# A change to a kernel

A Trainium2 kernel in Tile for eight cores. Each change is traced through the code before it is run; then its result is given, and at the end why.

## The inputs

From the reference program:

~~~python
kernel_name = 'mk_flamingo_gated_d1_seqx_r8_34ac9a'
~~~

The reference program's inputs, by name, type and shape, before any split over the cores:

~~~text
x: bfloat16 [16, 128, 256]
ctx_2048: bfloat16 [16, 128, 256]
g_xattn: bfloat16 [1]
g_ffn: bfloat16 [1]
L0_xattn_ssm_kernel: bfloat16 [16, 256]
L0_xattn_D: bfloat16 [16]
L0_ffn_w_norm: bfloat16 [256]
L0_ffn_w_router: bfloat16 [256, 32]
L0_ffn_w_gate: bfloat16 [32, 256, 176]
L0_ffn_w_up: bfloat16 [32, 256, 176]
L0_ffn_w_down: bfloat16 [32, 176, 256]
L0_ffn_sw_gate: bfloat16 [256, 704]
L0_ffn_sw_up: bfloat16 [256, 704]
L0_ffn_sw_down: bfloat16 [704, 256]
L0_ffn_w_shared_gate: bfloat16 [256, 1]
~~~

## The kernel

This version passes the check below.

~~~python
from concourse import mybir, bass
from concourse.masks import make_identity
BF = mybir.dt.bfloat16
F32 = mybir.dt.float32
F16 = mybir.dt.float16
U16 = mybir.dt.uint16
ALU = mybir.AluOpType
ACT = mybir.ActivationFunctionType
ALL = ("core_a", "core_b", "hbm")
FT = [(0, 128), (128, 128), (256, 128), (384, 128), (512, 128), (640, 64)]
def bc(a, dim, n):
    shp = list(a.shape)
    shp[dim] = n
    return a.broadcast_to(shp)
def input_shard_spec():
    return {
        "x": (None, ALL, None),
        "ctx_2048": (None, ALL, None),
        "L0_xattn_ssm_kernel": (ALL, None),
        "L0_xattn_D": (ALL,),
        "L0_ffn_w_gate": (ALL, None, None),
        "L0_ffn_w_up": (ALL, None, None),
        "L0_ffn_w_down": (ALL, None, None),
    }
def kernel(tc, ins, outs):
    nc = tc.nc
    out = outs[0]
    G = [list(range(8))]
    pid = nc.partition_id()
    def kernel(sb, cp, psum_mm, psum_tr, psum_acc, every, mall, wall, yall, fin):
        v, s, g, te, sy = nc.vector, nc.scalar, nc.gpsimd, nc.tensor, nc.sync
        def T(shape, dt=BF, name=None, pool=sb):
            return pool.tile(shape, dt, name=name)
        def mm(name="mm"):
            return psum_mm.tile([128, 512], F32, name=name, tag="mm")
        def tr(shape, dt, name="tr"):
            return psum_tr.tile(shape, dt, name=name, tag="tr")
        def acc(name="acc"):
            return psum_acc.tile([128, 512], F32, name=name, tag="acc")
        rows = lambda a, t: a[:, :, :].rearrange("b r l -> (b r) l")[t * 128:(t + 1) * 128, :]
        rows2 = lambda a: a[:, :, :].rearrange("b r l -> (b r) l").rearrange("(t p) l -> p t l", t=2)
        kp = nc.dram_tensor("kp", [2, 384], BF)
        ka = kp.ap()
        ctx_sb = T([128, 2, 256], name="ctx_sb")
        x_sb = T([128, 2, 256], name="x_sb")
        wz = T([128, 512], name="wz")
        Dsb = T([128, 2], name="Dsb")
        gg = T([128, 2], name="gg")
        Tk = T([128, 2, 256], name="Tk")
        wr = T([128, 2, 33], name="wr")
        wn = T([128, 2], name="wn")
        swg = T([128, 2, 704], name="swg")
        swu = T([128, 2, 704], name="swu")
        swd = T([128, 6, 256], name="swd")
        wg = T([128, 4, 2, 176], name="wg")
        wu = T([128, 4, 2, 176], name="wu")
        wd = T([88, 4, 2, 256], name="wd")
        dum = T([128, 2], F32, name="dum")
        sy.dma_start(out=ctx_sb[:], in_=rows2(ins["ctx_2048"]))
        s.dma_start(out=ka[:, 128:384], in_=ins["L0_xattn_ssm_kernel"][:, :])
        zer = T([2, 128], name="zer")
        v.memset(zer[:], 0.0)
        sy.dma_start(out=ka[:, 0:128], in_=zer[:])
        sy.dma_start(out=x_sb[:], in_=rows2(ins["x"]))
        sy.dma_start(out=Dsb[:], in_=bc(ins["L0_xattn_D"][:].unsqueeze(0), 0, 128))
        sy.dma_start(out=gg[:, 0:1], in_=bc(ins["g_xattn"][:].unsqueeze(0), 0, 128))
        sy.dma_start(out=gg[:, 1:2], in_=bc(ins["g_ffn"][:].unsqueeze(0), 0, 128))
        sy.dma_start(out=Tk[:], in_=bass.AP(tensor=ka.tensor, offset=ka.offset + 1, ap=[[1, 128], [384, 2], [1, 256]]))
        sy.dma_start(out=wr[:, :, 0:32], in_=ins["L0_ffn_w_router"][:, :].rearrange("(k p) e -> p k e", k=2))
        sy.dma_start(out=wr[:, :, 32:33], in_=ins["L0_ffn_w_shared_gate"][:, :].rearrange("(k p) e -> p k e", k=2))
        sy.dma_start(out=wn[:], in_=ins["L0_ffn_w_norm"][:].rearrange("(k p) -> p k", k=2))
        sy.dma_start(out=swg[:], in_=ins["L0_ffn_sw_gate"][:, :].rearrange("(k p) f -> p k f", k=2))
        sy.dma_start(out=swu[:], in_=ins["L0_ffn_sw_up"][:, :].rearrange("(k p) f -> p k f", k=2))
        sd = ins["L0_ffn_sw_down"]
        sy.dma_start(out=swd[:, 0:5, :], in_=sd[0:640, :].rearrange("(k p) d -> p k d", k=5))
        sy.dma_start(out=swd[0:64, 5, :], in_=sd[640:704, :])
        sy.dma_start(out=wg[:], in_=ins["L0_ffn_w_gate"][:, :, :].rearrange("e (k p) f -> p e k f", k=2))
        sy.dma_start(out=wu[:], in_=ins["L0_ffn_w_up"][:, :, :].rearrange("e (k p) f -> p e k f", k=2))
        sy.dma_start(out=wd[:], in_=ins["L0_ffn_w_down"][:, :, :].rearrange("e (k p) d -> p e k d", k=2))
        v.memset(dum[:], 0.0)
        v.memset(wz[:], 0.0)
        s.activation(dum[:], dum[:], ACT.Tanh)
        ident = T([128, 128], name="ident")
        make_identity(nc, ident[:])
        id32 = T([128, 128], F32, name="id32")
        id16 = T([128, 128], F16, name="id16")
        mhalf = T([128, 2], F32, name="mhalf")
        ones = T([128, 128], name="ones")
        SB = T([128, 128], name="SB")
        LT = T([128, 128], name="LT")
        TR = T([128, 128], name="TR")
        LE = T([128, 128], name="LE")
        anti = T([128, 128], name="anti")
        av32 = T([128, 128], F32, name="av32")
        v3 = lambda a: a[:].rearrange("p (b r) -> p b r", b=8)
        sel = lambda o, i, pat, base, cm: g.affine_select(out=o, in_=i, pattern=pat, compare_op=ALU.is_ge, fill=0.0, base=base, channel_multiplier=cm)
        v.memset(ones[:], 1.0)
        v.memset(av32[:], 1.0 / 256)
        v.memset(anti[:], 0.0)
        v.memset(mhalf[:], -0.5)
        v.tensor_copy(id32[:], ident[:])
        v.tensor_copy(id16[:], ident[:])
        g.affine_select(out=anti[:], in_=anti[:], compare_op=ALU.not_equal, fill=1.0, base=-127, pattern=[[1, 128]], channel_multiplier=1)
        rst = T([128, 8, 8], name="rst")
        v.memset(rst[:], 1.0)
        v.memset(rst[:, :, 0:1], 0.0)
        ftab = T([128, 15], name="ftab")
        v.memset(ftab[:], 0.0)
        v.memset(ftab[:, 0:7], 1.0)
        flag = T([128, 8], name="flag")
        def warm(n):
            w = mm("wps")
            for i in range(n):
                te.matmul(w[:], wz[:, 0:128], wz[:], start=True, stop=True)
        warm(4)
        tg = T([128, 2], F32, name="tg")
        crev = [T([128, 256], name=f"crev{t}") for t in range(2)]
        pk = [tr([128, 256], BF, "kT") for t in range(2)]
        kT2 = [T([128, 2, 16, 16], name=f"kT2_{t}") for t in range(2)]
        ka2 = [T([128, 2, 16, 16], name=f"ka_{t}") for t in range(2)]
        kb2 = [T([128, 2, 16, 16], name=f"kb_{t}") for t in range(2)]
        for t in range(2):
            c0 = ctx_sb[:, t, 127:128]
            rv = bass.AP(tensor=c0.tensor, offset=c0.offset, ap=[list(c0.ap[0]), [128, 2], [-1, 128]])
            v.tensor_copy(crev[t][:].rearrange("p (a c) -> p a c", a=2), rv)
            for lb in range(2):
                te.transpose(pk[t][:, lb * 128:(lb + 1) * 128], crev[t][:, lb * 128:(lb + 1) * 128], ident[:])
            src = bc(pk[t][:].rearrange("p (b j) -> p b j", j=8).unsqueeze(2), 2, 2)
            s.activation(kT2[t][:].rearrange("p l b (u j) -> p (l b) u j", u=2), src, ACT.Copy, scale=0.25)
        warm(15)
        s.activation(tg[:], gg[:], ACT.Tanh)
        st = T([128, 2, 6], F32, name="st")
        mv = T([128, 2, 2], F32, name="mv")
        rt = T([128, 2], F32, name="rt")
        def split(t):
            v.tensor_scalar(ka2[t][:].bitcast(U16), kT2[t][:].bitcast(U16), 0xFFE0, None, ALU.bitwise_and)
            v.tensor_tensor(kb2[t][:], kT2[t][:], ka2[t][:], ALU.subtract)
        AD = T([128, 2, 128], F16, name="AD")
        for h in range(2):
            g.tensor_scalar(AD[:, h, :], anti[:], Dsb[:, h:h + 1], None, ALU.mult)
        v.bn_stats(st[:, 0, :], x_sb[:, 0, :])
        split(0)
        v.bn_stats(st[:, 1, :], x_sb[:, 1, :])
        for t in range(2):
            v.bn_aggr(mv[:, t, :], st[:, t, :])
        v.tensor_scalar(rt[:], mv[:, :, 1], 1e-5, None, ALU.add)
        g.tensor_tensor(rt[:], rt[:], mhalf[:], ALU.pow)
        kv = [[[T([128, 16, 8, 8], F16, name=f"kv{t}{lb}{w}") for w in range(2)] for lb in range(2)] for t in range(2)]
        def mkkv(eng, t, lb, w):
            in0 = bc(kT2[t][:, lb, :, 0:8].unsqueeze(2), 2, 8)
            b0 = (ka2, kb2)[w][t][:, lb, :, 0:8]
            in1 = bass.AP(tensor=b0.tensor, offset=b0.offset, ap=[list(b0.ap[0]), [16, 16], [1, 8], [1, 8]])
            eng.tensor_tensor(kv[t][lb][w][:], in0, in1, ALU.mult)
        TA = T([128, 2, 128], F16, name="TA")
        q = [T([128, 256], F32, name=f"q{t}") for t in range(2)]
        qT2 = [T([128, 2, 16, 16], F32, name=f"qT2_{t}") for t in range(2)]
        pq = [None, None]
        def mkq(t):
            s.activation(q[t][:], x_sb[:, t, :], ACT.Identity, scale=rt[:, t:t + 1], bias=qb[:, t:t + 1])
            pq[t] = tr([128, 256], F32, "qT")
            for lb in range(2):
                te.transpose(pq[t][:, lb * 128:(lb + 1) * 128], q[t][:, lb * 128:(lb + 1) * 128], id32[:])
            src = bc(pq[t][:].rearrange("p (b j) -> p b j", j=8).unsqueeze(2), 2, 2)
            s.copy(qT2[t][:].rearrange("p l b (u j) -> p (l b) u j", u=2), src)
        qb = T([128, 2], F32, name="qb")
        wnf = T([128, 2], F32, name="wnf")
        mkkv(v, 0, 0, 0)
        v.tensor_scalar(rt[:], rt[:], tg[:, 0:1], 16.0, ALU.mult, ALU.mult)
        v.scalar_tensor_tensor(qb[:], mv[:, :, 0], -1.0, rt[:], ALU.mult, ALU.mult)
        mkkv(v, 0, 0, 1)
        v.tensor_tensor(TA[:], Tk[:, :, 0:128], AD[:], ALU.add)
        mkq(0)
        split(1)
        mkkv(g, 1, 0, 1)
        mkkv(g, 1, 1, 1)
        mkkv(v, 0, 1, 0)
        mkkv(v, 0, 1, 1)
        v.tensor_scalar(wnf[:], wn[:], (1 + 1e-6) ** -0.5, None, ALU.mult)
        x1 = [acc(f"x1_{t}") for t in range(2)]
        prod = [[T([128, 8, 128], F32, name=f"prod{t}{lo}") for lo in range(2)] for t in range(2)]
        pad = [[T([128, 4, 128], F32, name=f"pad{t}{lo}") for lo in range(2)] for t in range(2)]
        def conv(t, lo, h):
            C = mm("C")
            kvh = lambda lb, w: kv[t][lb][w][:].rearrange("p (b h) d j -> p b h (d j)", h=2)[:, :, h, :]
            Cv = C[:].rearrange("p (b c) -> p b c", b=8)
            terms = [(TA[:, h, :], lo, w) for w in range(2)]
            if lo == 1:
                terms = [(Tk[:, h, 128:256], 0, w) for w in range(2)] + terms
            for i, (st_, lb, w) in enumerate(terms):
                te.matmul(Cv, st_, kvh(lb, w), start=(i == 0), stop=(i == len(terms) - 1))
            b0 = qT2[t][:, lo, h, 0:8]
            qv = bass.AP(tensor=b0.tensor, offset=b0.offset, ap=[list(b0.ap[0]), [32, 8], [1, 8], [1, 8]])
            pv = prod[t][lo][:].rearrange("p d (b h j) -> p b h d j", b=8, h=2)[:, :, h]
            v.tensor_tensor(pv, C[:].rearrange("p (b d j) -> p b d j", b=8, d=8), qv, ALU.mult)
            hv = lambda a: a.rearrange("p d (b h j) -> p d b h j", b=8, h=2)[:, :, :, h]
            eng = v if (t == 1 and lo == 1 and h == 1) else g
            eng.tensor_tensor(hv(pad[t][lo][:]), hv(prod[t][lo][:, 0:4]), hv(prod[t][lo][:, 4:8]), ALU.add)
        def dsum(t, lo):
            if lo == 0:
                te.matmul(x1[t][:, 0:256], ident[:], x_sb[:, t, :], start=True, stop=False)
            for d in range(4):
                te.matmul(x1[t][:, lo * 128:(lo + 1) * 128], pad[t][lo][:, d, :], id32[:], start=False, stop=(d == 3 and lo == 1))
        wr32 = T([128, 2, 33], F32, name="wr32")
        wrc = T([128, 2, 33], F32, name="wrc")
        conv(0, 0, 0)
        conv(0, 0, 1)
        mkq(1)
        for k in range(2):
            s.activation(wr32[:, k, :], wr[:, k, :], ACT.Copy, scale=wnf[:, k:k + 1])
        conv(0, 1, 0)
        conv(0, 1, 1)
        wm = tr([128, 512], F32, "wm")
        for k in range(2):
            te.matmul(wm[:, 0:33], av32[:], wr32[:, k, :], start=(k == 0), stop=(k == 1))
        sel(v3(LT), v3(ones), [[16, 8], [0, 16]], -1, -1)
        sel(v3(LE), v3(ones), [[16, 8], [0, 16]], 15, -1)
        g.tensor_tensor(SB[:], LE[:], LT[:], ALU.subtract)
        sel(TR[:], SB[:], [[1, 128]], -1, -1)
        dsum(0, 0)
        mkkv(v, 1, 0, 0)
        conv(1, 0, 0)
        conv(1, 0, 1)
        dsum(0, 1)
        v.tensor_tensor(wrc[:], wr32[:], bc(wm[:, 0:33].unsqueeze(1), 1, 2), ALU.subtract)
        mkkv(v, 1, 1, 0)
        v.tensor_copy(flag[:], ftab[:, bass.ds(7 - pid, 8)])
        conv(1, 1, 0)
        conv(1, 1, 1)
        x1s = [T([128, 256], F32, name=f"x1s{t}") for t in range(2)]
        xT = [T([128, 256], F32, name=f"xT{t}") for t in range(2)]
        lg = [None, None]
        st2 = T([128, 2, 6], F32, name="st2")
        mv2 = T([128, 2, 2], F32, name="mv2")
        rr = [T([128, 1], F32, name=f"rr{t}") for t in range(2)]
        xh = T([128, 2, 256], F16, name="xh")
        m8 = [T([128, 8], F32, name=f"m8_{t}") for t in range(2)]
        nm = [T([128, 1], F32, name=f"nm{t}") for t in range(2)]
        mask = T([128, 2, 32], name="mask")
        rp = T([128, 2, 32], F32, name="rp")
        lgs = [T([128, 33], F32, name=f"lgs{t}") for t in range(2)]
        def xtrans(t):
            s.copy(x1s[t][:], x1[t][:, 0:256])
            pt = tr([128, 256], F32, "xT")
            for k in range(2):
                te.transpose(pt[:, k * 128:(k + 1) * 128], x1s[t][:, k * 128:(k + 1) * 128], id32[:])
            s.copy(xT[t][:], pt[:])
        def logits(t):
            lg[t] = mm("lg")
            for k in range(2):
                te.matmul(lg[t][:, 0:33], xT[t][:, k * 128:(k + 1) * 128], wrc[:, k, :], start=(k == 0), stop=(k == 1))
        def stats(t):
            v.bn_stats(st2[:, t, :], x1[t][:, 0:256])
            v.bn_aggr(mv2[:, t, :], st2[:, t, :])
            v.tensor_scalar(rr[t][:], mv2[:, t, 1:2], 1e-11 / (1 + 1e-6), None, ALU.add)
            g.tensor_tensor(rr[t][:], rr[t][:], mhalf[:, 0:1], ALU.pow)
        def topk(t):
            l32 = lg[t][:, 0:32]
            v.max(m8[t][:], l32)
            v.tensor_scalar(nm[t][:], m8[t][:, 0:1], -1.0, None, ALU.mult)
            v.memset(m8[t][:, 4:8], 3.0e38)
            v.match_replace(rp[:, t, :], m8[t][:], l32, 3.2e38)
            v.tensor_scalar(mask[:, t, :], rp[:, t, :], 3.1e38, None, ALU.is_ge)
        def norm(t):
            v.tensor_scalar(xh[:, t, :], x1s[t][:], mv2[:, t, 0:1], rr[t][:, 0:1], ALU.subtract, ALU.mult)
        ex = T([128, 2, 32], F32, name="ex")
        es = T([128, 2], F32, name="es")
        gs = T([128, 2], F32, name="gs")
        wt = T([128, 2, 32], F16, name="wt")
        px = tr([128, 2, 2, 128], F16, "xnT")
        xnT = T([128, 2, 2, 128], F16, name="xnT")
        def expo(t):
            v.tensor_copy(lgs[t][:], lg[t][:, 0:33])
            v.tensor_tensor(nm[t][:], nm[t][:], rr[t][:], ALU.mult)
            s.activation(ex[:, t, :], lgs[t][:, 0:32], ACT.Exp, scale=rr[t][:, 0:1], bias=nm[t][:, 0:1], accum_out=es[:, t:t + 1])
        def xntr(t):
            for k in range(2):
                te.transpose(px[:, k, t, :], xh[:, t, k * 128:(k + 1) * 128], id16[:])
        xtrans(0)
        stats(0)
        dsum(1, 0)
        dsum(1, 1)
        logits(0)
        topk(0)
        xtrans(1)
        norm(0)
        expo(0)
        stats(1)
        logits(1)
        warm(3)
        xntr(0)
        topk(1)
        incm = cp.remote_dma_broadcast_einops(mall[:], mask[:].rearrange("p t e -> p (t e)"), remote_sem=cp.sems[1], repeat="R p f -> S p R f")
        norm(1)
        incx = cp.remote_dma_broadcast_einops(every[:], xh[:].rearrange("p t l -> p (t l)"), remote_sem=cp.sems[0], repeat="R p f -> S p R f")
        iota16 = T([128, 128, 16], name="iota16")
        g.iota(iota16[:], pattern=[[1, 128], [0, 16]], base=1, channel_multiplier=0, allow_small_or_imprecise_dtypes=True)
        iop = T([128, 1], F32, name="iop")
        g.iota(iop[:], pattern=[[0, 1]], base=1, channel_multiplier=1, allow_small_or_imprecise_dtypes=True)
        cp.wait_inc(cp.sems[0], incx, acquire=[every[:]])
        cp.wait_inc(cp.sems[1], incm, acquire=[mall[:]])
        xntr(1)
        warm(2)
        v.tensor_scalar(xnT[:, 0], px[:, 0], wnf[:, 0:1], None, ALU.mult)
        s.activation(xnT[:, 1], px[:, 1], ACT.Copy, scale=wnf[:, 1:2])
        expo(1)
        s.activation(dum[:], dum[:], ACT.Silu)
        hs = T([128, 6, 256], name="hs")
        gu = [None] * 6
        def up(fi):
            f0, fs = FT[fi]
            gu[fi] = mm("gu")
            for w, (wt_, o) in enumerate(((swg, 0), (swu, 256))):
                for k in range(2):
                    te.matmul(gu[fi][0:fs, o:o + 256], wt_[:, k, f0:f0 + fs], xnT[:, k].rearrange("p t c -> p (t c)"), start=(k == 0), stop=(k == 1))
        def act(fi):
            f0, fs = FT[fi]
            sg = sb.tile([128, 256], BF, name="sg", tag="sg", bufs=2)
            s.activation(sg[0:fs, :], gu[fi][0:fs, 0:256], ACT.Silu)
            v.tensor_tensor(hs[0:fs, fi, :], gu[fi][0:fs, 256:512], sg[0:fs, :], ALU.mult)
        M2 = T([128, 8, 8], name="M2")
        I2 = T([128, 8, 8], name="I2")
        mf = T([128, 8, 64], name="mf")
        mv4 = mall[:].rearrange("p R (t e) -> p t e R", t=2)
        v.tensor_copy(M2[:].rearrange("p (t e) R -> p t e R", t=2), mv4[:, :, bass.ds(pid * 4, 4), :])
        v.tensor_tensor_scan(I2[:].rearrange("p a b -> p (a b)"), rst[:].rearrange("p a b -> p (a b)"), M2[:].rearrange("p a b -> p (a b)"), 0.0, ALU.mult, ALU.add)
        v.tensor_tensor(mf[:], mall[:], bc(flag[:].unsqueeze(2), 2, 64), ALU.mult)
        up(0)
        pp = tr([128, 512], F32, "pp")
        pos = pp[:, 0:64].rearrange("p (a R) -> p a R", R=8)
        te.matmul(pos, LT[:], bc(I2[:, :, 7:8], 2, 8), start=True, stop=False)
        te.matmul(pos[:, :, 1:8], SB[:], I2[:, :, 0:7], start=False, stop=False)
        te.matmul(pos[:, 4:8, :], ones[:], bc(I2[:, 0:4, 7:8], 2, 8), start=False, stop=False)
        te.matmul(pos, TR[:], M2[:], start=False, stop=True)
        posx = T([128, 16, 4], name="posx")
        v.scalar_tensor_tensor(posx[:].rearrange("p (R t) e -> p t e R", t=2), pos.rearrange("p (t e) R -> p t e R", t=2), 1.0, M2[:].rearrange("p (t e) R -> p t e R", t=2), ALU.add, ALU.mult)
        po = tr([128, 512], F32, "po")
        for R in range(8):
            te.matmul(po[:, 0:64], LT[:], mall[:, R, :], start=(R == 0), stop=False)
        for R in range(8):
            te.matmul(po[:, 0:64], SB[:], mf[:, R, :], start=False, stop=False)
        te.matmul(po[:, 0:64], TR[:], mask[:].rearrange("p t e -> p (t e)"), start=False, stop=False)
        for R in range(8):
            te.matmul(po[:, 32:64], ones[:], mall[:, R, 0:32], start=False, stop=(R == 7))
        up(1)
        Pt = {}
        xe_ps = [None, None]
        xeT = [T([128, 2, 2, 128], F16, name=f"xeT{ep}") for ep in range(2)]
        def mkP(ep, hf):
            Pt[ep, hf] = P = T([128, 128, 8, 2], name=f"P{ep}{hf}")
            in0 = bc(posx[:, hf * 8:(hf + 1) * 8, ep * 2:ep * 2 + 2].unsqueeze(1), 1, 128)
            v.tensor_tensor(P[:], in0, iota16[:].rearrange("p s (a e) -> p s a e", e=2), ALU.is_equal)
        def gather(ep, hf):
            if hf == 0:
                xe_ps[ep] = mm(f"xe{ep}")
            for i in range(8):
                R, t = hf * 4 + i // 2, i % 2
                for k in range(2):
                    te.matmul(xe_ps[ep][:, k * 256:(k + 1) * 256].rearrange("p (s e) -> p s e", e=2), every[:, R, t * 256 + k * 128:t * 256 + (k + 1) * 128], Pt[ep, hf][:, :, i, :], start=(hf == 0 and i == 0 and k == 0), stop=(hf == 1 and i == 7 and k == 1))
        def xevac(ep):
            s.activation(xeT[ep][:, 0], xe_ps[ep][:, 0:256].rearrange("p (s e) -> p e s", e=2), ACT.Copy, scale=wnf[:, 0:1])
            v.tensor_scalar(xeT[ep][:, 1], xe_ps[ep][:, 256:512].rearrange("p (s e) -> p e s", e=2), wnf[:, 1:2], None, ALU.mult)
        mkP(0, 0)
        poso = T([128, 64], name="poso")
        v.scalar_tensor_tensor(poso[:], po[:, 0:64], 1.0, mask[:].rearrange("p t e -> p (t e)"), ALU.add, ALU.mult)
        poT_ps = tr([64, 128], BF, "poT")
        te.transpose(poT_ps[:], poso[:], ident[:])
        poT = T([64, 128], name="poT")
        act(0)
        v.tensor_copy(poT[:], poT_ps[:])
        pd = nc.dram_tensor("pd", [4, 8, 2, 128], BF)
        pda = pd.ap()
        for t in range(2):
            sy.dma_start(out=pda[:, :, t, :].rearrange("e R k -> R e k"), in_=poT[t * 32:(t + 1) * 32, :])
        posB = [T([128, 8, 2, 128], name=f"posB{e}") for e in range(4)]
        for e in range(4):
            sy.dma_start(out=posB[e][:].rearrange("p R t k -> p (R t k)"), in_=bass.AP(tensor=pda.tensor, offset=pda.offset + e * 2048, ap=[[0, 128], [1, 2048]]))
        mkP(0, 1)
        gather(0, 0)
        up(2)
        act(1)
        v.reciprocal(es[:], es[:])
        v.tensor_scalar(es[:], es[:], tg[:, 1:2], None, ALU.mult)
        for t in range(2):
            v.tensor_scalar(wt[:, t, :], ex[:, t, :], es[:, t:t + 1], None, ALU.mult)
        incw = cp.remote_dma_broadcast_einops(wall[:], wt[:].rearrange("p t e -> p (t e)"), remote_sem=cp.sems[8], repeat="R p f -> S p R f")
        cp.wait_inc(cp.sems[8], incw, acquire=[wall[:]])
        gather(0, 1)
        mkP(1, 0)
        up(3)
        act(2)
        W2 = T([128, 8, 2, 4], F16, name="W2")
        xevac(0)
        mkP(1, 1)
        v.tensor_copy(W2[:], wall[:].rearrange("p R (t e) -> p R t e", t=2)[:, :, :, bass.ds(pid * 4, 4)])
        act(3)
        gather(1, 0)
        ws = T([128, 4], F32, name="ws")
        wsp = [None, None]
        def slotw(ep):
            wsp[ep] = tr([128, 512], F32, "wsp")
            for hf in range(2):
                for i in range(8):
                    R, t = hf * 4 + i // 2, i % 2
                    for e in range(2):
                        te.matmul(wsp[ep][:, e:e + 1], Pt[ep, hf][:, :, i, e], W2[:, R, t, ep * 2 + e:ep * 2 + e + 1], start=(hf == 0 and i == 0 and e == 0), stop=(hf == 1 and i == 7 and e == 1))
        y = [T([128, 256], name=f"y{e}") for e in range(4)]
        incy = [None] * 4
        gue = [None] * 4
        he = [None] * 4
        shp = [acc(f"shp{t}") for t in range(2)]
        def sdown(t):
            for fi, (f0, fs) in enumerate(FT):
                te.matmul(shp[t][:, 0:256], hs[0:fs, fi, t * 128:(t + 1) * 128], swd[0:fs, fi, :], start=(fi == 0), stop=(fi == 5))
        def eup(e):
            gue[e] = mm("gue")
            for w, wt_ in enumerate((wg, wu)):
                for ft in range(2):
                    for k in range(2):
                        o = (w * 2 + ft) * 128
                        te.matmul(gue[e][0:88, o:o + 128], wt_[:, e, k, ft * 88:(ft + 1) * 88], xeT[e // 2][:, k, e % 2, :], start=(k == 0), stop=(k == 1))
        def eact(e):
            sge = sb.tile([88, 256], BF, name="sge", tag="sge", bufs=2)
            he[e] = sb.tile([88, 256], BF, name="he", tag="he", bufs=2)
            s.activation(sge[:], gue[e][0:88, 0:256], ACT.Silu)
            v.tensor_tensor(he[e][:], gue[e][0:88, 256:512], sge[:], ALU.mult)
        def edown(e):
            yp = mm("yp")
            for ft in range(2):
                te.matmul(yp[:, 0:256], he[e][:, ft * 128:(ft + 1) * 128], wd[:, e, ft, :], start=(ft == 0), stop=(ft == 1))
            s.activation(y[e][:], yp[:, 0:256], ACT.Copy, scale=ws[:, e:e + 1])
            incy[e] = cp.remote_dma_broadcast_einops(yall[e][:], y[e][:], remote_sem=cp.sems[2 + e], repeat="R p f -> S p R f")
            cp.wait_inc(cp.sems[2 + e], incy[e], acquire=[yall[e][:]])
        PT = [T([128, 8, 2, 128], name=f"PT{e}") for e in range(4)]
        def mkPT(e):
            v.tensor_scalar(PT[e][:], posB[e][:], iop[:, 0:1], None, ALU.is_equal)
        op = [None, None]
        def combine(e, t):
            for R in range(8):
                te.matmul(op[t][:, 0:256], PT[e][:, R, t, :], yall[e][:, R, :], start=(e == 0 and R == 0), stop=(e == 3 and R == 7))
        slotw(0)
        eup(0)
        eact(0)
        v.tensor_copy(ws[:, 0:2], wsp[0][:, 0:2])
        eup(1)
        eact(1)
        gather(1, 1)
        edown(0)
        edown(1)
        up(4)
        xevac(1)
        act(4)
        slotw(1)
        up(5)
        eup(2)
        act(5)
        eact(2)
        v.tensor_copy(ws[:, 2:4], wsp[1][:, 0:2])
        eup(3)
        eact(3)
        mkPT(0)
        sdown(0)
        edown(2)
        sdown(1)
        edown(3)
        mkPT(1)
        r1 = T([128, 2], F32, name="r1")
        b1 = T([128, 2], F32, name="b1")
        b2 = T([128, 2], F32, name="b2")
        gl = T([128, 2], F32, name="gl")
        base = [T([128, 256], F32, name=f"base{t}") for t in range(2)]
        g.tensor_scalar(r1[:], mv2[:, :, 1], 1e-5, None, ALU.add)
        g.tensor_tensor(r1[:], r1[:], mhalf[:], ALU.pow)
        g.tensor_scalar(b1[:], r1[:], tg[:, 1:2], None, ALU.mult)
        g.tensor_tensor(b2[:], b1[:], mv2[:, :, 0], ALU.mult)
        g.tensor_scalar(b2[:], b2[:], -1.0, None, ALU.mult)
        g.tensor_scalar(b1[:], b1[:], 1.0, None, ALU.add)
        for t in range(2):
            g.tensor_scalar(gl[:, t:t + 1], lgs[t][:, 32:33], rr[t][:, 0:1], None, ALU.mult)
        s.activation(gs[:], gl[:], ACT.Tanh, scale=0.5)
        g.tensor_scalar(gs[:], gs[:], 0.5, 0.5, ALU.mult, ALU.add)
        g.tensor_scalar(gs[:], gs[:], tg[:, 1:2], None, ALU.mult)
        for t in range(2):
            s.activation(base[t][:], x1s[t][:], ACT.Identity, scale=b1[:, t:t + 1], bias=b2[:, t:t + 1])
        mkPT(2)
        mkPT(3)
        for t in range(2):
            v.scalar_tensor_tensor(base[t][:], shp[t][:, 0:256], gs[:, t:t + 1], base[t][:], ALU.mult, ALU.add)
        op = [acc(f"op{t}") for t in range(2)]
        for e in range(4):
            for t in range(2):
                combine(e, t)
        res = [T([128, 256], name=f"res{t}") for t in range(2)]
        incf = []
        for t in range(2):
            v.tensor_tensor(res[t][:], op[t][:, 0:256], base[t][:], ALU.add)
            incf.append(cp.remote_dma_broadcast_einops(fin[t][:], res[t][:], remote_sem=cp.sems[6 + t], repeat="R (b r) l -> S (R r) b l", sizes={"b": 8, "r": 16}))
        for t in range(2):
            cp.wait_inc(cp.sems[6 + t], incf[t], acquire=[fin[t][:]])
            sy.dma_start(out=out[t * 8:(t + 1) * 8, :, :].rearrange("b p l -> p b l"), in_=fin[t][:])
    with tc.sbuf_pool(name="sb", bufs=1) as sb, tc.psum_pool(name="pmm", bufs=4) as psum_mm, tc.psum_pool(name="ptr", bufs=2) as psum_tr, tc.psum_pool(name="pacc", bufs=2) as psum_acc:
        every = sb.tile([128, 8, 512], F16, name="every")
        mall = sb.tile([128, 8, 64], BF, name="mall")
        wall = sb.tile([128, 8, 64], F16, name="wall")
        yall = [sb.tile([128, 8, 256], BF, name=f"yall{e}") for e in range(4)]
        fin = [sb.tile([128, 8, 256], BF, name=f"fin{t}") for t in range(2)]
        with tc.collective(replica_groups=G, shared_outs=[every[:], mall[:], wall[:]] + [a[:] for a in yall] + [a[:] for a in fin], sems=9) as cp:
            with tc.manual_schedule():
                kernel(sb, cp, psum_mm, psum_tr, psum_acc, every, mall, wall, yall, fin)
~~~

## The check

Each version is built for the chip and then run in the instruction-level simulator with its race detector on. The run must end, and the outputs must be finite and agree with the reference within bounds. A version can fail by a data race, a semaphore race, a deadlock, NaN or inf, wrong values, a read of memory that it has not written, or a refusal by the build. The simulator fills memory that was never written with NaN and refuses most reads of bytes that still belong to an earlier tile. Tile gives a tile its slot at its first write; tiles of one tag take their slots in the order in which the code first writes them, while other ready work may be reordered; a deadlock over slots is found when the kernel is built.

## Change 1, to the kernel above

~~~diff
--- before.py
+++ after.py
@@ -27,7 +27,7 @@
     out = outs[0]
     G = [list(range(8))]
     pid = nc.partition_id()
-    def kernel(sb, cp, psum_mm, psum_tr, psum_acc, every, mall, wall, yall, fin):
+    def kernel(sb, cp, psum_mm, psum_tr, psum_acc, every, mall, yall, fin):
         v, s, g, te, sy = nc.vector, nc.scalar, nc.gpsimd, nc.tensor, nc.sync
         def T(shape, dt=BF, name=None, pool=sb):
             return pool.tile(shape, dt, name=name)
@@ -101,6 +101,10 @@
         v.tensor_copy(id32[:], ident[:])
         v.tensor_copy(id16[:], ident[:])
         g.affine_select(out=anti[:], in_=anti[:], compare_op=ALU.not_equal, fill=1.0, base=-127, pattern=[[1, 128]], channel_multiplier=1)
+        iota16 = T([128, 128, 16], name="iota16")
+        g.iota(iota16[:], pattern=[[1, 128], [0, 16]], base=1, channel_multiplier=0, allow_small_or_imprecise_dtypes=True)
+        iop = T([128, 1], F32, name="iop")
+        g.iota(iop[:], pattern=[[0, 1]], base=1, channel_multiplier=1, allow_small_or_imprecise_dtypes=True)
         rst = T([128, 8, 8], name="rst")
         v.memset(rst[:], 1.0)
         v.memset(rst[:, :, 0:1], 0.0)
@@ -140,6 +144,7 @@
             g.tensor_scalar(AD[:, h, :], anti[:], Dsb[:, h:h + 1], None, ALU.mult)
         v.bn_stats(st[:, 0, :], x_sb[:, 0, :])
         split(0)
+        split(1)
         v.bn_stats(st[:, 1, :], x_sb[:, 1, :])
         for t in range(2):
             v.bn_aggr(mv[:, t, :], st[:, t, :])
@@ -170,7 +175,6 @@
         mkkv(v, 0, 0, 1)
         v.tensor_tensor(TA[:], Tk[:, :, 0:128], AD[:], ALU.add)
         mkq(0)
-        split(1)
         mkkv(g, 1, 0, 1)
         mkkv(g, 1, 1, 1)
         mkkv(v, 0, 1, 0)
@@ -192,8 +196,8 @@
             qv = bass.AP(tensor=b0.tensor, offset=b0.offset, ap=[list(b0.ap[0]), [32, 8], [1, 8], [1, 8]])
             pv = prod[t][lo][:].rearrange("p d (b h j) -> p b h d j", b=8, h=2)[:, :, h]
             v.tensor_tensor(pv, C[:].rearrange("p (b d j) -> p b d j", b=8, d=8), qv, ALU.mult)
+        def fold(eng, t, lo, h):
             hv = lambda a: a.rearrange("p d (b h j) -> p d b h j", b=8, h=2)[:, :, :, h]
-            eng = v if (t == 1 and lo == 1 and h == 1) else g
             eng.tensor_tensor(hv(pad[t][lo][:]), hv(prod[t][lo][:, 0:4]), hv(prod[t][lo][:, 4:8]), ALU.add)
         def dsum(t, lo):
             if lo == 0:
@@ -203,29 +207,37 @@
         wr32 = T([128, 2, 33], F32, name="wr32")
         wrc = T([128, 2, 33], F32, name="wrc")
         conv(0, 0, 0)
+        fold(g, 0, 0, 0)
         conv(0, 0, 1)
+        fold(g, 0, 0, 1)
         mkq(1)
         for k in range(2):
             s.activation(wr32[:, k, :], wr[:, k, :], ACT.Copy, scale=wnf[:, k:k + 1])
+        mkkv(v, 1, 0, 0)
         conv(0, 1, 0)
+        fold(g, 0, 1, 0)
         conv(0, 1, 1)
+        fold(g, 0, 1, 1)
+        mkkv(v, 1, 1, 0)
+        conv(1, 0, 0)
+        fold(g, 1, 0, 0)
+        conv(1, 0, 1)
+        fold(g, 1, 0, 1)
         wm = tr([128, 512], F32, "wm")
         for k in range(2):
             te.matmul(wm[:, 0:33], av32[:], wr32[:, k, :], start=(k == 0), stop=(k == 1))
+        dsum(0, 0)
+        conv(1, 1, 0)
+        fold(v, 1, 1, 0)
+        conv(1, 1, 1)
+        fold(v, 1, 1, 1)
+        dsum(0, 1)
+        v.tensor_tensor(wrc[:], wr32[:], bc(wm[:, 0:33].unsqueeze(1), 1, 2), ALU.subtract)
+        v.tensor_copy(flag[:], ftab[:, bass.ds(7 - pid, 8)])
         sel(v3(LT), v3(ones), [[16, 8], [0, 16]], -1, -1)
         sel(v3(LE), v3(ones), [[16, 8], [0, 16]], 15, -1)
         g.tensor_tensor(SB[:], LE[:], LT[:], ALU.subtract)
         sel(TR[:], SB[:], [[1, 128]], -1, -1)
-        dsum(0, 0)
-        mkkv(v, 1, 0, 0)
-        conv(1, 0, 0)
-        conv(1, 0, 1)
-        dsum(0, 1)
-        v.tensor_tensor(wrc[:], wr32[:], bc(wm[:, 0:33].unsqueeze(1), 1, 2), ALU.subtract)
-        mkkv(v, 1, 1, 0)
-        v.tensor_copy(flag[:], ftab[:, bass.ds(7 - pid, 8)])
-        conv(1, 1, 0)
-        conv(1, 1, 1)
         x1s = [T([128, 256], F32, name=f"x1s{t}") for t in range(2)]
         xT = [T([128, 256], F32, name=f"xT{t}") for t in range(2)]
         lg = [None, None]
@@ -245,7 +257,7 @@
                 te.transpose(pt[:, k * 128:(k + 1) * 128], x1s[t][:, k * 128:(k + 1) * 128], id32[:])
             s.copy(xT[t][:], pt[:])
         def logits(t):
-            lg[t] = mm("lg")
+            lg[t] = tr([128, 512], F32, "lg")
             for k in range(2):
                 te.matmul(lg[t][:, 0:33], xT[t][:, k * 128:(k + 1) * 128], wrc[:, k, :], start=(k == 0), stop=(k == 1))
         def stats(t):
@@ -265,58 +277,63 @@
         ex = T([128, 2, 32], F32, name="ex")
         es = T([128, 2], F32, name="es")
         gs = T([128, 2], F32, name="gs")
-        wt = T([128, 2, 32], F16, name="wt")
-        px = tr([128, 2, 2, 128], F16, "xnT")
-        xnT = T([128, 2, 2, 128], F16, name="xnT")
+        pw = T([128, 2, 4, 8, 2], name="pw")
+        px = [None, None]
+        xnT = [T([128, 2, 128], F16, name=f"xnT{t}") for t in range(2)]
         def expo(t):
             v.tensor_copy(lgs[t][:], lg[t][:, 0:33])
             v.tensor_tensor(nm[t][:], nm[t][:], rr[t][:], ALU.mult)
             s.activation(ex[:, t, :], lgs[t][:, 0:32], ACT.Exp, scale=rr[t][:, 0:1], bias=nm[t][:, 0:1], accum_out=es[:, t:t + 1])
         def xntr(t):
+            px[t] = tr([128, 2, 128], F16, "xnT")
             for k in range(2):
-                te.transpose(px[:, k, t, :], xh[:, t, k * 128:(k + 1) * 128], id16[:])
+                te.transpose(px[t][:, k, :], xh[:, t, k * 128:(k + 1) * 128], id16[:])
+        hs = [[T([128, 2, 128], name=f"hs{t}{fp}") for fp in range(3)] for t in range(2)]
+        gu = {}
+        def up(t, fp):
+            gu[t, fp] = G_ = mm("gu")
+            for i in range(2):
+                f0, fs = FT[fp * 2 + i]
+                for w, wt_ in enumerate((swg, swu)):
+                    o = (w * 2 + i) * 128
+                    for k in range(2):
+                        te.matmul(G_[0:fs, o:o + 128], wt_[:, k, f0:f0 + fs], xnT[t][:, k, :], start=(k == 0), stop=(k == 1))
+        def act(t, fp):
+            G_ = gu[t, fp]
+            sg = sb.tile([128, 256], BF, name="sg", tag="sg", bufs=3)
+            hv = hs[t][fp][:].rearrange("p i c -> p (i c)")
+            for r0, r1, c1 in ([(0, 128, 256)] if fp < 2 else [(0, 64, 256), (64, 128, 128)]):
+                s.activation(sg[r0:r1, 0:c1], G_[r0:r1, 0:c1], ACT.Silu)
+            for r0, r1, c1 in ([(0, 128, 256)] if fp < 2 else [(0, 64, 256), (64, 128, 128)]):
+                v.tensor_tensor(hv[r0:r1, 0:c1], G_[r0:r1, 256:256 + c1], sg[r0:r1, 0:c1], ALU.mult)
         xtrans(0)
         stats(0)
         dsum(1, 0)
-        dsum(1, 1)
         logits(0)
         topk(0)
-        xtrans(1)
         norm(0)
         expo(0)
+        dsum(1, 1)
+        xntr(0)
+        for k in range(2):
+            v.tensor_scalar(xnT[0][:, k, :], px[0][:, k, :], wnf[:, k:k + 1], None, ALU.mult)
+        xtrans(1)
         stats(1)
+        up(0, 0)
         logits(1)
-        warm(3)
-        xntr(0)
+        up(0, 1)
         topk(1)
         incm = cp.remote_dma_broadcast_einops(mall[:], mask[:].rearrange("p t e -> p (t e)"), remote_sem=cp.sems[1], repeat="R p f -> S p R f")
         norm(1)
         incx = cp.remote_dma_broadcast_einops(every[:], xh[:].rearrange("p t l -> p (t l)"), remote_sem=cp.sems[0], repeat="R p f -> S p R f")
-        iota16 = T([128, 128, 16], name="iota16")
-        g.iota(iota16[:], pattern=[[1, 128], [0, 16]], base=1, channel_multiplier=0, allow_small_or_imprecise_dtypes=True)
-        iop = T([128, 1], F32, name="iop")
-        g.iota(iop[:], pattern=[[0, 1]], base=1, channel_multiplier=1, allow_small_or_imprecise_dtypes=True)
         cp.wait_inc(cp.sems[0], incx, acquire=[every[:]])
         cp.wait_inc(cp.sems[1], incm, acquire=[mall[:]])
         xntr(1)
-        warm(2)
-        v.tensor_scalar(xnT[:, 0], px[:, 0], wnf[:, 0:1], None, ALU.mult)
-        s.activation(xnT[:, 1], px[:, 1], ACT.Copy, scale=wnf[:, 1:2])
+        up(0, 2)
         expo(1)
         s.activation(dum[:], dum[:], ACT.Silu)
-        hs = T([128, 6, 256], name="hs")
-        gu = [None] * 6
-        def up(fi):
-            f0, fs = FT[fi]
-            gu[fi] = mm("gu")
-            for w, (wt_, o) in enumerate(((swg, 0), (swu, 256))):
-                for k in range(2):
-                    te.matmul(gu[fi][0:fs, o:o + 256], wt_[:, k, f0:f0 + fs], xnT[:, k].rearrange("p t c -> p (t c)"), start=(k == 0), stop=(k == 1))
-        def act(fi):
-            f0, fs = FT[fi]
-            sg = sb.tile([128, 256], BF, name="sg", tag="sg", bufs=2)
-            s.activation(sg[0:fs, :], gu[fi][0:fs, 0:256], ACT.Silu)
-            v.tensor_tensor(hs[0:fs, fi, :], gu[fi][0:fs, 256:512], sg[0:fs, :], ALU.mult)
+        v.tensor_scalar(xnT[1][:, 0, :], px[1][:, 0, :], wnf[:, 0:1], None, ALU.mult)
+        v.tensor_scalar(xnT[1][:, 1, :], px[1][:, 1, :], wnf[:, 1:2], None, ALU.mult)
         M2 = T([128, 8, 8], name="M2")
         I2 = T([128, 8, 8], name="I2")
         mf = T([128, 8, 64], name="mf")
@@ -324,7 +341,6 @@
         v.tensor_copy(M2[:].rearrange("p (t e) R -> p t e R", t=2), mv4[:, :, bass.ds(pid * 4, 4), :])
         v.tensor_tensor_scan(I2[:].rearrange("p a b -> p (a b)"), rst[:].rearrange("p a b -> p (a b)"), M2[:].rearrange("p a b -> p (a b)"), 0.0, ALU.mult, ALU.add)
         v.tensor_tensor(mf[:], mall[:], bc(flag[:].unsqueeze(2), 2, 64), ALU.mult)
-        up(0)
         pp = tr([128, 512], F32, "pp")
         pos = pp[:, 0:64].rearrange("p (a R) -> p a R", R=8)
         te.matmul(pos, LT[:], bc(I2[:, :, 7:8], 2, 8), start=True, stop=False)
@@ -333,6 +349,8 @@
         te.matmul(pos, TR[:], M2[:], start=False, stop=True)
         posx = T([128, 16, 4], name="posx")
         v.scalar_tensor_tensor(posx[:].rearrange("p (R t) e -> p t e R", t=2), pos.rearrange("p (t e) R -> p t e R", t=2), 1.0, M2[:].rearrange("p (t e) R -> p t e R", t=2), ALU.add, ALU.mult)
+        act(0, 0)
+        up(1, 0)
         po = tr([128, 512], F32, "po")
         for R in range(8):
             te.matmul(po[:, 0:64], LT[:], mall[:, R, :], start=(R == 0), stop=False)
@@ -341,7 +359,6 @@
         te.matmul(po[:, 0:64], TR[:], mask[:].rearrange("p t e -> p (t e)"), start=False, stop=False)
         for R in range(8):
             te.matmul(po[:, 32:64], ones[:], mall[:, R, 0:32], start=False, stop=(R == 7))
-        up(1)
         Pt = {}
         xe_ps = [None, None]
         xeT = [T([128, 2, 2, 128], F16, name=f"xeT{ep}") for ep in range(2)]
@@ -360,109 +377,36 @@
             s.activation(xeT[ep][:, 0], xe_ps[ep][:, 0:256].rearrange("p (s e) -> p e s", e=2), ACT.Copy, scale=wnf[:, 0:1])
             v.tensor_scalar(xeT[ep][:, 1], xe_ps[ep][:, 256:512].rearrange("p (s e) -> p e s", e=2), wnf[:, 1:2], None, ALU.mult)
         mkP(0, 0)
-        poso = T([128, 64], name="poso")
-        v.scalar_tensor_tensor(poso[:], po[:, 0:64], 1.0, mask[:].rearrange("p t e -> p (t e)"), ALU.add, ALU.mult)
-        poT_ps = tr([64, 128], BF, "poT")
-        te.transpose(poT_ps[:], poso[:], ident[:])
-        poT = T([64, 128], name="poT")
-        act(0)
-        v.tensor_copy(poT[:], poT_ps[:])
-        pd = nc.dram_tensor("pd", [4, 8, 2, 128], BF)
+        act(0, 1)
+        up(1, 1)
+        pwv = lambda i: pw[:, i].rearrange("p e R t -> p t R e")
+        r4 = lambda a: a.rearrange("p (t R e) -> p t R e", t=2, R=8)
+        v.scalar_tensor_tensor(pwv(0), r4(po[:, 0:64]), 1.0, r4(mask[:].rearrange("p t e -> p (t e)")), ALU.add, ALU.mult)
+        v.reciprocal(es[:], es[:])
+        for t in range(2):
+            v.tensor_scalar(pw[:, 1, :, :, t].rearrange("p e R -> p R e"), ex[:, t, :].rearrange("p (R e) -> p R e", e=4), es[:, t:t + 1], tg[:, 1:2], ALU.mult, ALU.mult)
+        gather(0, 0)
+        mkP(0, 1)
+        act(0, 2)
+        pT_ps = tr([128, 128], BF, "pT")
+        te.transpose(pT_ps[:], pw[:].rearrange("p i e R t -> p (i e R t)"), ident[:])
+        pT = T([128, 128], name="pT")
+        s.copy(pT[:], pT_ps[:])
+        pd = nc.dram_tensor("pd", [128, 128], BF)
         pda = pd.ap()
-        for t in range(2):
-            sy.dma_start(out=pda[:, :, t, :].rearrange("e R k -> R e k"), in_=poT[t * 32:(t + 1) * 32, :])
-        posB = [T([128, 8, 2, 128], name=f"posB{e}") for e in range(4)]
+        sy.dma_start(out=pda[:, :], in_=pT[:])
+        pwB = [[T([128, 8, 2, 128], name=f"pwB{i}{e}") for e in range(4)] for i in range(2)]
         for e in range(4):
-            sy.dma_start(out=posB[e][:].rearrange("p R t k -> p (R t k)"), in_=bass.AP(tensor=pda.tensor, offset=pda.offset + e * 2048, ap=[[0, 128], [1, 2048]]))
-        mkP(0, 1)
-        gather(0, 0)
-        up(2)
-        act(1)
-        v.reciprocal(es[:], es[:])
-        v.tensor_scalar(es[:], es[:], tg[:, 1:2], None, ALU.mult)
-        for t in range(2):
-            v.tensor_scalar(wt[:, t, :], ex[:, t, :], es[:, t:t + 1], None, ALU.mult)
-        incw = cp.remote_dma_broadcast_einops(wall[:], wt[:].rearrange("p t e -> p (t e)"), remote_sem=cp.sems[8], repeat="R p f -> S p R f")
-        cp.wait_inc(cp.sems[8], incw, acquire=[wall[:]])
+            for i in range(2):
+                sy.dma_start(out=pwB[i][e][:].rearrange("p R t k -> p (R t k)"), in_=bass.AP(tensor=pda.tensor, offset=pda.offset + (i * 4 + e) * 2048, ap=[[0, 128], [1, 2048]]))
+        act(1, 0)
         gather(0, 1)
         mkP(1, 0)
-        up(3)
-        act(2)
-        W2 = T([128, 8, 2, 4], F16, name="W2")
+        act(1, 1)
+        up(1, 2)
         xevac(0)
+        gather(1, 0)
         mkP(1, 1)
-        v.tensor_copy(W2[:], wall[:].rearrange("p R (t e) -> p R t e", t=2)[:, :, :, bass.ds(pid * 4, 4)])
-        act(3)
-        gather(1, 0)
-        ws = T([128, 4], F32, name="ws")
-        wsp = [None, None]
-        def slotw(ep):
-            wsp[ep] = tr([128, 512], F32, "wsp")
-            for hf in range(2):
-                for i in range(8):
-                    R, t = hf * 4 + i // 2, i % 2
-                    for e in range(2):
-                        te.matmul(wsp[ep][:, e:e + 1], Pt[ep, hf][:, :, i, e], W2[:, R, t, ep * 2 + e:ep * 2 + e + 1], start=(hf == 0 and i == 0 and e == 0), stop=(hf == 1 and i == 7 and e == 1))
-        y = [T([128, 256], name=f"y{e}") for e in range(4)]
-        incy = [None] * 4
-        gue = [None] * 4
-        he = [None] * 4
-        shp = [acc(f"shp{t}") for t in range(2)]
-        def sdown(t):
-            for fi, (f0, fs) in enumerate(FT):
-                te.matmul(shp[t][:, 0:256], hs[0:fs, fi, t * 128:(t + 1) * 128], swd[0:fs, fi, :], start=(fi == 0), stop=(fi == 5))
-        def eup(e):
-            gue[e] = mm("gue")
-            for w, wt_ in enumerate((wg, wu)):
-                for ft in range(2):
-                    for k in range(2):
-                        o = (w * 2 + ft) * 128
-                        te.matmul(gue[e][0:88, o:o + 128], wt_[:, e, k, ft * 88:(ft + 1) * 88], xeT[e // 2][:, k, e % 2, :], start=(k == 0), stop=(k == 1))
-        def eact(e):
-            sge = sb.tile([88, 256], BF, name="sge", tag="sge", bufs=2)
-            he[e] = sb.tile([88, 256], BF, name="he", tag="he", bufs=2)
-            s.activation(sge[:], gue[e][0:88, 0:256], ACT.Silu)
-            v.tensor_tensor(he[e][:], gue[e][0:88, 256:512], sge[:], ALU.mult)
-        def edown(e):
-            yp = mm("yp")
-            for ft in range(2):
-                te.matmul(yp[:, 0:256], he[e][:, ft * 128:(ft + 1) * 128], wd[:, e, ft, :], start=(ft == 0), stop=(ft == 1))
-            s.activation(y[e][:], yp[:, 0:256], ACT.Copy, scale=ws[:, e:e + 1])
-            incy[e] = cp.remote_dma_broadcast_einops(yall[e][:], y[e][:], remote_sem=cp.sems[2 + e], repeat="R p f -> S p R f")
-            cp.wait_inc(cp.sems[2 + e], incy[e], acquire=[yall[e][:]])
-        PT = [T([128, 8, 2, 128], name=f"PT{e}") for e in range(4)]
-        def mkPT(e):
-            v.tensor_scalar(PT[e][:], posB[e][:], iop[:, 0:1], None, ALU.is_equal)
-        op = [None, None]
-        def combine(e, t):
-            for R in range(8):
-                te.matmul(op[t][:, 0:256], PT[e][:, R, t, :], yall[e][:, R, :], start=(e == 0 and R == 0), stop=(e == 3 and R == 7))
-        slotw(0)
-        eup(0)
-        eact(0)
-        v.tensor_copy(ws[:, 0:2], wsp[0][:, 0:2])
-        eup(1)
-        eact(1)
-        gather(1, 1)
-        edown(0)
-        edown(1)
-        up(4)
-        xevac(1)
-        act(4)
-        slotw(1)
-        up(5)
-        eup(2)
-        act(5)
-        eact(2)
-        v.tensor_copy(ws[:, 2:4], wsp[1][:, 0:2])
-        eup(3)
-        eact(3)
-        mkPT(0)
-        sdown(0)
-        edown(2)
-        sdown(1)
-        edown(3)
-        mkPT(1)
         r1 = T([128, 2], F32, name="r1")
         b1 = T([128, 2], F32, name="b1")
         b2 = T([128, 2], F32, name="b2")
@@ -481,28 +425,84 @@
         g.tensor_scalar(gs[:], gs[:], tg[:, 1:2], None, ALU.mult)
         for t in range(2):
             s.activation(base[t][:], x1s[t][:], ACT.Identity, scale=b1[:, t:t + 1], bias=b2[:, t:t + 1])
+        y = [T([128, 256], name=f"y{e}") for e in range(4)]
+        incy = [None] * 4
+        gue = [None] * 4
+        he = [None] * 4
+        shp = [acc(f"shp{t}") for t in range(2)]
+        def sdown(t):
+            for fi, (f0, fs) in enumerate(FT):
+                te.matmul(shp[t][:, 0:256], hs[t][fi // 2][0:fs, fi % 2, :], swd[0:fs, fi, :], start=(fi == 0), stop=(fi == 5))
+            v.scalar_tensor_tensor(base[t][:], shp[t][:, 0:256], gs[:, t:t + 1], base[t][:], ALU.mult, ALU.add)
+        def eup(e):
+            gue[e] = mm("gue")
+            for w, wt_ in enumerate((wg, wu)):
+                for ft in range(2):
+                    for k in range(2):
+                        o = (w * 2 + ft) * 128
+                        te.matmul(gue[e][0:88, o:o + 128], wt_[:, e, k, ft * 88:(ft + 1) * 88], xeT[e // 2][:, k, e % 2, :], start=(k == 0), stop=(k == 1))
+        def eact(e):
+            sge = sb.tile([88, 256], BF, name="sge", tag="sge", bufs=2)
+            he[e] = sb.tile([88, 256], BF, name="he", tag="he", bufs=2)
+            s.activation(sge[:], gue[e][0:88, 0:256], ACT.Silu)
+            v.tensor_tensor(he[e][:], gue[e][0:88, 256:512], sge[:], ALU.mult)
+        def edown(e):
+            yp = mm("yp")
+            for ft in range(2):
+                te.matmul(yp[:, 0:256], he[e][:, ft * 128:(ft + 1) * 128], wd[:, e, ft, :], start=(ft == 0), stop=(ft == 1))
+            s.copy(y[e][:], yp[:, 0:256])
+            incy[e] = cp.remote_dma_broadcast_einops(yall[e][:], y[e][:], remote_sem=cp.sems[2 + e], repeat="R p f -> S p R f")
+            cp.wait_inc(cp.sems[2 + e], incy[e], acquire=[yall[e][:]])
+        PT = [T([128, 8, 2, 128], name=f"PT{e}") for e in range(4)]
+        def mkPT(e):
+            v.tensor_scalar(PT[e][:], pwB[0][e][:], iop[:, 0:1], None, ALU.is_equal)
+            v.tensor_tensor(PT[e][:], PT[e][:], pwB[1][e][:], ALU.mult)
+        def combine(e, t):
+            for R in range(8):
+                te.matmul(op[t][:, 0:256], PT[e][:, R, t, :], yall[e][:, R, :], start=(e == 0 and R == 0), stop=(e == 3 and R == 7))
+        def finish(t):
+            res = T([128, 256], name=f"res{t}")
+            v.tensor_tensor(res[:], op[t][:, 0:256], base[t][:], ALU.add)
+            incf = cp.remote_dma_broadcast_einops(fin[t][:], res[:], remote_sem=cp.sems[6 + t], repeat="R (b r) l -> S (R r) b l", sizes={"b": 8, "r": 16})
+            cp.wait_inc(cp.sems[6 + t], incf, acquire=[fin[t][:]])
+            sy.dma_start(out=out[t * 8:(t + 1) * 8, :, :].rearrange("b p l -> p b l"), in_=fin[t][:])
+        eup(0)
+        eact(0)
+        eup(1)
+        eact(1)
+        gather(1, 1)
+        edown(0)
+        edown(1)
+        act(1, 2)
+        xevac(1)
+        sdown(0)
+        mkPT(0)
+        eup(2)
+        eact(2)
+        eup(3)
+        eact(3)
+        sdown(1)
+        edown(2)
+        mkPT(1)
+        edown(3)
+        op = [tr([128, 512], F32, f"op{t}") for t in range(2)]
+        combine(0, 0)
+        combine(0, 1)
         mkPT(2)
+        combine(1, 0)
+        combine(1, 1)
         mkPT(3)
-        for t in range(2):
-            v.scalar_tensor_tensor(base[t][:], shp[t][:, 0:256], gs[:, t:t + 1], base[t][:], ALU.mult, ALU.add)
-        op = [acc(f"op{t}") for t in range(2)]
-        for e in range(4):
-            for t in range(2):
-                combine(e, t)
-        res = [T([128, 256], name=f"res{t}") for t in range(2)]
-        incf = []
-        for t in range(2):
-            v.tensor_tensor(res[t][:], op[t][:, 0:256], base[t][:], ALU.add)
-            incf.append(cp.remote_dma_broadcast_einops(fin[t][:], res[t][:], remote_sem=cp.sems[6 + t], repeat="R (b r) l -> S (R r) b l", sizes={"b": 8, "r": 16}))
-        for t in range(2):
-            cp.wait_inc(cp.sems[6 + t], incf[t], acquire=[fin[t][:]])
-            sy.dma_start(out=out[t * 8:(t + 1) * 8, :, :].rearrange("b p l -> p b l"), in_=fin[t][:])
+        combine(2, 0)
+        combine(3, 0)
+        finish(0)
+        combine(2, 1)
+        combine(3, 1)
+        finish(1)
     with tc.sbuf_pool(name="sb", bufs=1) as sb, tc.psum_pool(name="pmm", bufs=4) as psum_mm, tc.psum_pool(name="ptr", bufs=2) as psum_tr, tc.psum_pool(name="pacc", bufs=2) as psum_acc:
         every = sb.tile([128, 8, 512], F16, name="every")
         mall = sb.tile([128, 8, 64], BF, name="mall")
-        wall = sb.tile([128, 8, 64], F16, name="wall")
         yall = [sb.tile([128, 8, 256], BF, name=f"yall{e}") for e in range(4)]
         fin = [sb.tile([128, 8, 256], BF, name=f"fin{t}") for t in range(2)]
-        with tc.collective(replica_groups=G, shared_outs=[every[:], mall[:], wall[:]] + [a[:] for a in yall] + [a[:] for a in fin], sems=9) as cp:
+        with tc.collective(replica_groups=G, shared_outs=[every[:], mall[:]] + [a[:] for a in yall] + [a[:] for a in fin], sems=8) as cp:
             with tc.manual_schedule():
-                kernel(sb, cp, psum_mm, psum_tr, psum_acc, every, mall, wall, yall, fin)
+                kernel(sb, cp, psum_mm, psum_tr, psum_acc, every, mall, yall, fin)
~~~

### Trace

1. The hunks, in order.
- `wall` leaves the signature.
- `iota16` and `iop` are filled earlier on gpsimd.
- `split(1)` moves ahead of the second `bn_stats`.
- `fold` is cut out of `conv`; the pass for t=1, lo=1, h=0 goes to vector.
- The conv, `mkkv`, `wm`, `dsum` and `sel` calls are reordered.
- `lg` moves from tag `mm` to tag `tr`.
- `px`, `xnT`, `hs` and `gu` are split per t. `pw` is new, `wt` goes, `sg` gets bufs=3.
- `warm(3)` and `warm(2)` go; `up`/`act` are interleaved anew.
- `poso`, `poT`, `posB`, `W2`, `ws`, `slotw` and the `sems[8]` broadcast go. `pT`, `pd` [128,128] and eight `pwB` tiles arrive.
- The gate and `base` block moves earlier. `sdown` now does the base update, and `edown` copies without a scale.
- `mkPT` multiplies by the weight, `op` moves to `tr`, `finish(t)` is new, and sems go from 9 to 8.

2. Early order. `split(1)` reads `kT2[1]`, written in the earlier t loop. `conv(1, 0, 0)` needs `kv[1][0][0]` from `mkkv(v, 1, 0, 0)`, `kv[1][0][1]` from `mkkv(g, 1, 0, 1)`, and `qT2[1]` from `mkq(1)`; all stand above it. `conv(1, 1, 0)` also needs `mkkv(v, 1, 1, 0)`, also above. Each `dsum(t, lo)` follows both folds of its `pad`. `wrc` follows the `wm` matmuls. `SB`, `LT` and `TR` are first read by `pos`, long after the `sel` calls. All closed.

3. Could tag `tr`, with two slots, deadlock now? First writes run: pk0, pk1, qT0, qT1, wm, xT0, lg0, px0, xT1, lg1, px1, pp, po, pT, op0, op1. Each tile is sure of a slot if the tile two back is finished with, which is what "needs" means below.
- lg0 needs wm; its reader `wrc` is earlier.
- px0 needs xT0; `s.copy(xT[t][:], pt[:])` is earlier.
- xT1 needs lg0; `topk(0)` and `expo(0)` precede `xtrans(1)`.
- lg1 needs px0; the `xnT[0]` loop precedes `xtrans(1)`.
- px1 needs xT1, already copied.
- pp needs lg1; `expo(1)` is above the `pp` matmuls.
- po needs px1; both `xnT[1]` writes are above.
- pT needs pp; `posx` is above. op0 needs po; the `pwv(0)` line is above. op1 needs pT; `s.copy(pT[:], pT_ps[:])` is above.
No reader stands after the write that needs its slot.

4. Tag `mm`, four slots. After the convs: gu00, gu01 and gu02 are live; `act(0, 0)` frees gu00; gu10 makes three live; `act(0, 1)` frees gu01; gu11 makes three (gu02, gu10, gu11); xe0 makes four. `act(0, 2)`, `act(1, 0)` and `act(1, 1)` free three, then gu12 makes two. `xevac(0)` frees xe0 and xe1 comes.
With gu12 and xe1 held, gue0, gue1, yp0 and yp1 need at most two more, each drained by its own `eact` or `s.copy`. Would strict rotation force yp0 onto gu12's slot, whose `act(1, 2)` comes later? The same rotation would have put the old yp1 on xe1's slot ahead of its `xevac(1)`, and that version builds; allocation comes from whatever slots are free. Four suffice. Tag `acc` holds x1_0, x1_1, shp0, shp1; the x1 readers all precede `sdown(0)`.

5. `up(t, fp)`: columns o = 0, 128, 256, 384 are gate i0, gate i1, up i0, up i1. Each group starts at k=0 and stops at k=1 before the next start, so the bank-wide clearing of bits that the Trainium skill gives for PSUM harms no open sum. At fp=2, i=0 has 128 rows and i=1 has 64, so gate i1 and up i1 lack rows 64..127. `act` uses `(0, 64, 256), (64, 128, 128)`: rows 64..127 touch only columns 0:128 and 256:384, all written. `sdown` reads `hs[t][2][0:64, 1, :]` for fi=5, written. The NaN suspicion ends there.

6. `xnT[0]` is written before `up(0, 0)`, and `xnT[1]` before `up(1, 0)`. Fp16 PSUM reads by VectorE are legal, and the transposes have unit step and even length.

7. Index check of `pw`, axes (i, e, R, t). `r4(po[:, 0:64])` reads column t*32+R*4+e, the expert numbering of the old `poT` path. The weight view takes `ex[:, t, :]` as (R e) into `pw[:, 1, :, :, t]`. All 128 columns are written: 64 for i=0, then 32 for each t. The transpose gives row i*64+e*16+R*2+t. The read offset `(i * 4 + e) * 2048` is row i*64+e*16, and 2048 elements are 16 rows (R, t) of 128 tokens. This agrees with `"p R t k -> p (R t k)"`.
Output strides for t, R, e are 1, 2, 16: three free dims, as `posx` had. The scalars `es` and `tg` are both fp32.

8. Who writes `es`? `accum_out` in `expo(0)` and `expo(1)`, both above `v.reciprocal`. `pd` is written on `sy` from `pT`, then read on `sy`. The Trainium skill says queue order alone does not order DMAs. The dependence must come from tracking of the `pd` tensor, the same kind of access as `kp`, which is written and read through `ka`. Offsets stay inside 16384 elements: the last is 7*2048+2047 = 16383.

9. Value: formerly y was scaled by the slot weight on the owner; now the sender scales nothing and `PT` carries the token's weight. `PT` is zero where the slot does not match, because a masked position is 0 and `iop` starts at 1. The product is algebraically equal. The weight is rounded to bf16, the precision y already had, so the error grows by roughly one bf16 rounding.

10. Collectives: indices are 0, 1, 2..5 and 6..7, so sems=8 covers them. The `sems[8]` wait went with its broadcast and with `W2`. `finish(0)` sends and waits before `finish(1)` sends; every core sends fin0 without needing fin1, so no cycle arises.

11. `op0` and `op1` are open together in separate tiles, hence separate banks. For t=0 the order is e=0, 1, 2, 3, with the start at e=0, R=0. `mkPT(2)` precedes `combine(2, 0)` and `mkPT(3)` precedes `combine(3, 0)`. `op` is assigned before the first `combine` call.

12. `base`, `gs` and `lgs`: the moved block follows `expo(1)` and `stats(1)`, and comes before `sdown(0)`, which updates `base` in place. No gpsimd operand in it is PSUM.

13. Space, since `pwB` adds 16384 bytes. Bytes per partition, rounded to 32:
- loads through `zer`: 23072
- constants, iotas and flags: 7424 (30496)
- `tg` through `wnf`, including `kv` 16384: 30944 (61440)
- `prod` 16384, `pad` 8192, `wr32`/`wrc` 576 (86592)
- `x1s` through `lgs`: 6112 (92704)
- `ex`, `es`, `gs`, `pw`, `xnT`, `hs`, `sg`: 6208 (98912)
- `M2`, `I2`, `mf`, `posx`: 1408 (100320)
- `P` 16384, `xeT` 2048, `pT` 256 (119008)
- `pwB` 32768 (151776)
- gate block and `base` 2176, `y` 2048, `sge`/`he` 2048 (158048)
- `PT` 16384, `res` 1024 (175456)
- `every` 8192, `mall` 1024, `yall` 16384, `fin` 8192 (209248)
The Trainium skill gives about 208 KiB usable. About 3.7 KB remains; scratch taken by unprinted helpers is not visible.

14. Weighing: no slot cycle, unwritten read or index error was found. The riskiest new access is the eight `pwB` reads of `pd`, closed by the offset sum of step 8 and the single full write `sy.dma_start(out=pda[:, :], in_=pT[:])`. The narrow space margin is the remaining doubt, ahead of the extra bf16 rounding. The forecast is a pass.

Verdict before the run: it passes the check (chance of passing: 82 in 100).

### Result

The version was refused by the build.

~~~text
AssertionError: scalar_tensor_tensor: out lowers to [[128, 128], [1, 2], [2, 8], [16, 4]], which has 3 free dimensions of more than one element; the compiler back end takes at most two besides the partition dimension (contiguous dimensions merge: slice or rearrange the operand so that they do, or issue one scalar_tensor_tensor per outer index) (the compiler back end: "ScalarTensorTensor instruction requires 2D or 3D inputs")
~~~

## Trying a fix

The message's out is `pwv(0)`, added by the change. `pw` is [128, 2, 4, 8, 2], so its row is 128 elements and e, R, t step by 16, 2 and 1. Viewed as `p t R e`, the output is [1, 2], [2, 8], [16, 4]: t could merge with R only if its step were 16, and R with e only if its step were 64. Three free dimensions remain, against two allowed for `scalar_tensor_tensor`. Step 7 counted them but excused them by `posx`; there t steps 4 over four e of step 1, which merge, leaving two. A repair can split the write without changing the layout that the transpose and the `pwB` reads use. One instruction per t does so, as the weight half already does.

~~~diff
--- before.py
+++ after.py
@@ -380,7 +380,6 @@
         act(0, 1)
         up(1, 1)
-        pwv = lambda i: pw[:, i].rearrange("p e R t -> p t R e")
-        r4 = lambda a: a.rearrange("p (t R e) -> p t R e", t=2, R=8)
-        v.scalar_tensor_tensor(pwv(0), r4(po[:, 0:64]), 1.0, r4(mask[:].rearrange("p t e -> p (t e)")), ALU.add, ALU.mult)
+        for t in range(2):
+            v.scalar_tensor_tensor(pw[:, 0, :, :, t].rearrange("p e R -> p R e"), po[:, t * 32:(t + 1) * 32].rearrange("p (R e) -> p R e", e=4), 1.0, mask[:, t, :].rearrange("p (R e) -> p R e", e=4), ALU.add, ALU.mult)
         v.reciprocal(es[:], es[:])
         for t in range(2):
~~~

Each output is now [2, 8], [16, 4], and both inputs are contiguous runs of 32. The two instructions cover the same 64 columns with the same values, and both reads of `po` still precede `op0`. The other `scalar_tensor_tensor` outputs have at most two free dimensions. The refusal came before slots were settled, so the narrow SBUF margin of about 3.7 KB and the reordered PSUM tiles are still untested; the counts nevertheless favour a pass. Chance of passing: 80 in 100.

The patched version passed the check.

The run confirms that the split write satisfies the builder and that the slots, space and values of the patched version hold in the simulator; it was not run on a chip. The patch cures the fault for the check. Both instructions write the layout that the transpose and the `pwB` reads expect. It gives up only the single-instruction form; no wait and no part of the reordering is lost, and no other printed place needs the same mend. No hunk was tested alone.

## Why change 1 failed

The deciding rule comes from the message: an operand of `scalar_tensor_tensor` may keep at most two free dimensions of more than one element once contiguous neighbours have merged. Before the change this instruction wrote the whole of `poso`, a contiguous [128, 64] tile that merges to one free dimension. The order of experts and halves was then made by the DMAs into `pda`, so the compute instruction never carried the permuted view.

On a chip. The build refuses this version, so no program exists and nothing reaches a chip.

The trace in hindsight. Step 7 listed the right steps and count, then took `posx` for a precedent without merging its dimensions: that view keeps two, so it never showed three to be accepted. The printed shapes suffice for this merge test, and the neighbouring `tensor_scalar` writes were already issued once per t.

Step 9 leaves out that the fp16 rounding of `wt` drops out, and that the rounding of y moves from after the scaling to before it. Step 10 is wrong that `finish(0)` waits before `finish(1)` sends: `cp.wait_inc` only declares that the semaphore will gain a count and holds no engine, so the later output DMA that reads `fin[0]` is what waits for it. Its conclusion that no cycle arises still stands. Step 2 is wrong that `SB`, `LT` and `TR` are first read by `pos`: `g.tensor_tensor(SB[:], LE[:], LT[:], ALU.subtract)` reads `LT` and `sel(TR[:], SB[:], [[1, 128]], -1, -1)` reads `SB` before it. Each of these reads follows the write of its tile, so the order is still closed. The space margin that step 14 doubted proved sufficient when the patched version was built.

To carry over. When a new rearranged view is passed to `scalar_tensor_tensor`, merge its adjacent free dimensions by step and count and require at most two to remain; do the same merge on any passing operand before calling it a precedent.
